# A change to a kernel

A Trainium2 kernel in raw Bass for eight cores. Each change is traced through the code before it is run; then its result is given, and at the end why.

## The inputs

From the reference program:

~~~python
kernel_name = 'mk_decoder_postln_d2_seqx_r8_21abf2'
~~~

The reference program's inputs, by name, type and shape, before any split over the cores:

~~~text
x: float32 [2, 512, 128]
ctx_768: float32 [2, 77, 96]
mask_1x1xSxS2_bk0: bool [1, 1, 512, 77]
L0_attn_ln_g: float32 [128]
L0_attn_ln_b: float32 [128]
L0_attn_Wq: float32 [128, 128]
L0_attn_bq: float32 [128]
L0_attn_Wk: float32 [128, 128]
L0_attn_bk: float32 [128]
L0_attn_Wv: float32 [128, 128]
L0_attn_bv: float32 [128]
L0_attn_Wo: float32 [128, 128]
L0_attn_bo: float32 [128]
L0_xattn_ln_gamma: float32 [128]
L0_xattn_ln_beta: float32 [128]
L0_xattn_Wq: float32 [128, 1024]
L0_xattn_Wkv: float32 [96, 2048]
L0_xattn_Wo: float32 [1024, 128]
L0_xattn_bo: float32 [128]
L0_ffn_shared_w1: float32 [512, 128]
L0_ffn_shared_b1: float32 [512]
L0_ffn_shared_w2: float32 [128, 512]
L0_ffn_shared_b2: float32 [128]
L0_ffn_router_w: float32 [8, 128]
L0_ffn_router_b: float32 [8]
L0_ffn_spec_w1: float32 [8, 512, 128]
L0_ffn_spec_b1: float32 [8, 512]
L0_ffn_spec_w2: float32 [8, 128, 512]
L0_ffn_spec_b2: float32 [8, 128]
L1_attn_ln_w: float32 [128]
L1_attn_ln_b: float32 [128]
L1_attn_Wq: float32 [128, 128]
L1_attn_Wk: float32 [128, 128]
L1_attn_Wv: float32 [128, 256]
L1_attn_Wb: float32 [128, 4]
L1_attn_o_norm_w: float32 [64]
L1_attn_Wo: float32 [256, 128]
L1_xattn_Wq: float32 [128, 128]
L1_xattn_bq: float32 [128]
L1_xattn_Wk: float32 [96, 128]
L1_xattn_bk: float32 [128]
L1_xattn_Wv: float32 [96, 128]
L1_xattn_bv: float32 [128]
L1_xattn_Wo: float32 [128, 128]
L1_xattn_bo: float32 [128]
L1_xattn_ln_gamma: float32 [128]
L1_xattn_ln_beta: float32 [128]
L1_ffn_gate_w: float32 [8, 128]
L1_ffn_expert_gate: float32 [8, 352, 128]
L1_ffn_expert_up: float32 [8, 352, 128]
L1_ffn_expert_down: float32 [8, 128, 352]
L1_ffn_shared_gate: float32 [352, 128]
L1_ffn_shared_up: float32 [352, 128]
L1_ffn_shared_down: float32 [128, 352]
~~~

## The kernel

This version passes the check below. Parts that the changes do not touch are left out, as marked.

~~~python
import numpy as np
import concourse.bass as bass
from concourse import mybir
from contextlib import ExitStack
FP = mybir.dt.float32
U32 = mybir.dt.uint32
I32 = mybir.dt.int32
U8 = mybir.dt.uint8
F16 = mybir.dt.float16
BF16 = mybir.dt.bfloat16
ALU = mybir.AluOpType
ACT = mybir.ActivationFunctionType
AX = mybir.AxisListType
CORES = 8
P = 128
B, S, D = 2, 512, 128
HT = S // P
OT = HT - 1
CTX, CD = 77, 96
XH, XD = 16, 64
XI = XH * XD
UH = XH // 2
UC = UH // 2
UNITS = 2 * HT
LAG = 3
E = 8
NE = E + 1
F0 = 512
C0 = F0 // P
# ... lines 30 to 32 left out
GH, GK, GV = 4, 32, 64
CH = 32
# ... lines 35 to 38 left out
EH = 16
EP = EH * CTX
EK = (EP + P - 1) // P
XP = XH // 2
# ... lines 43 to 52 stand in the diff
Y_HEAD = (4, 7)
MAGIC = float(0x5F3759DF)
# ... lines 55 to 62 left out
RTOT = _o
TABS = [("head8", 128), ("low_incl", CH), ("low16", CH), ("ehead", EH),
# ... lines 65 to 70 left out
TTOT = _o
def program(nc, a):
    ctx = ExitStack()
    with ctx:
        def sb(name, shape, dt=FP):
            return ctx.enter_context(nc.sbuf_tensor(name, shape, dt))
        def sem(name):
            return ctx.enter_context(nc.semaphore(name))
        ps = ctx.enter_context(nc.psum_tensor("ps", [P, 8, 512], FP))
        ident = sb("ident", [P, P])
        tabs = sb("tabs", [P, TTOT])
        cols = sb("cols", [P, len(COLS)])
        valid = sb("valid", [P, HT])
        rows = sb("rows", [P, RTOT])
        spread = sb("spread", [CTX, EK * P])
# ... lines 86 to 100 left out
        we = sb("we", [P, 2, 128])
        wekv = sb("wekv", [CD, 256])
        def tab(n):
            return tabs[:, TOFF[n][0]:TOFF[n][0] + TOFF[n][1]]
# ... lines 105 to 111 left out
        pre = sb("pre", [P, HT, D])
        bn6 = sb("bn6", [P, B * HT, 6])
        bn2 = sb("bn2", [P, B * HT, 2])
        rt = sb("rt", [P, 3, 64])
# ... lines 116 to 139 left out
        FW = GU + C1 * D
        FROOM = NE * FW
        FSLOTS = 5
        ARENA = FROOM + 8064 + FSLOTS * FW
        arena = sb("arena", [P, ARENA])
        cut = Carve(arena, 0, ARENA)
        a_oth, a_zo, a_xdT = cut(HT, D), cut(HT, D), cut(S)
        a_q, a_prod, a_th, a_o = cut(S), cut(S), cut(S), cut(S)
        a_v = a_prod
        a_end = cut.at
# ... lines 150 to 156 stand in the diff
        b_vo = cut(XK, P)
        b_pT = cut(XK, P)
        b_end = cut.at
        fw = arena[:, 0:FROOM].bitcast(F16).rearrange("p (s e f) -> p s e f", s=2, e=NE)
        cut = Carve(arena, FROOM, ARENA)
        hp = cut(2 * 2 * C0 * 512 // 2).bitcast(F16).rearrange("p (a s c n) -> p a s c n", a=2, s=2, n=512)
        cut = Carve(arena, FROOM, ARENA)
# ... lines 164 to 175 left out
        d_end = cut.at
        assert max(b_end, d_end) <= ARENA - FSLOTS * FW
        f_stage = Carve(arena, ARENA - FSLOTS * FW, ARENA)(FSLOTS, FW)
        cut = Carve(arena, max(b_end, FROOM + 4096), ARENA - FSLOTS * FW)
        xs = cut(S).bitcast(F16).rearrange("p (s n) -> p s n", s=2)
# ... lines 181 to 188 stand in the diff
        inv_back = inv_a.rearrange("p (j a m) -> p a m j", a=2, m=NM)
        d_T = wx[:, 0:3 * S].rearrange("p (w n) -> p w n", w=3)
        d_wT = wx[:, 3 * S:3 * S + P]
# ... lines 192 to 201 stand in the diff
        f_xs = flat[:, 3072:3072 + P].bitcast(F16).rearrange("p (s n) -> p s n", s=2)
        c_stage = [flat[:, 2 * F0 * k:2 * F0 * (k + 1)] for k in range(4)] + [f_stage[:, k, 0:2 * F0] for k in range(FSLOTS)]
        sems = {}
        def s(name):
            if name not in sems:
                sems[name] = sem(name)
            return sems[name]
# ... lines 209 to 236 left out
        def need(eng, *names):
            for n in names:
                if n in LATER_NAMES:
                    eng.wait_ge(s("in_later"), 16 * len(LATER))
                elif n in BEHIND_NAMES:
                    eng.wait_ge(s("in_behind"), 16 * len(BEHIND))
                else:
                    eng.wait_ge(s("in_" + n), 16)
        A, AD, X, F, G, EX, H = range(7)
# ... lines 246 to 251 left out
        def unit(u):
            o = UH * CTX * (u % 2)
            return b_s[:, u // 2 % 3, o:o + UH * CTX].rearrange("p (h k) -> p h k", k=CTX)
        def vT(p, k):
            o = XW * p + P * (k - p)
            return b_vT[:, o:o + P]
        def per_head(u, at):
            o = at + UH * (u % 6)
            return sm[:, o:o + UH]
        IN_B = 6
# ... lines 262 to 276 left out
        B_MAX, B_SUM, B_RS = 0, 208, 448
# ... lines 278 to 318 left out
        def _(pool):
# ... lines 320 to 326 stand in the diff
            def root(n, v, y, rows=P):
                pool.wait_ge(s("v_ready"), roots[0] + 1)
# ... lines 329 to 342 stand in the diff
            pool.wait_ge(s("c_acc"), NE - 1 + HT)
# ... lines 344 to 347 left out
            nc.gpsimd.memset(e_kT[:, EP:EK * P], 0.0).then_inc(s("d_zero"), 1)
            pool.wait_ge(s("d_pair"), 2)
            nc.gpsimd.tensor_tensor(k_root, k_sq, plus_half[:, 0:1].to_broadcast([P, NM]), ALU.pow).then_inc(
# ... lines 351 to 360 left out
            nc.gpsimd.tensor_tensor(wdo[:, :, :], wdo[:, :, :],
                                    col("d_on").unsqueeze(1).to_broadcast([P, 2, 128]), ALU.mult).then_inc(
                s("d_wdo"), 1)
            pool.wait_ge(s("e_side"), 1)
            nc.gpsimd.tensor_tensor(e_kT[:, 0:EP].rearrange("p (h k) -> p h k", k=CTX),
                                    e_k1[:, :].unsqueeze(1).to_broadcast([P, EH, CTX]),
                                    tab("ehead").unsqueeze(2).to_broadcast([P, EH, CTX]),
                                    ALU.mult).then_inc(s("e_kT"), 1)
# ... lines 369 to 375 stand in the diff
                nc.gpsimd.tensor_tensor(fw[:, 1, e, :], f_stage[:, e % FSLOTS, :], fw[:, 0, e, :],
                                        ALU.subtract).then_inc(s("f_split_pool"), 1)
            for e in range(BY_DVE_F, NE - 1):
                f_low_part(e)
            root(GH, rt[:, 0, 0:GH], rt[:, 2, 0:GH])
# ... lines 381 to 391 left out
        def _(act):
            def turn(use, g=None, b=None, dst=None, w=S):
                act.wait_ge(s("turned"), use + 1)
                kw = {}
                if g:
                    kw["scale"] = col(g)
                if b:
                    kw["bias"] = col(b)
                nc.scalar.activation(xT[:, 0:w] if dst is None else dst, ps[:, TURN_BANK[use], 0:w], ACT.Identity,
                                     **kw).then_inc(s("xT_ready"), 1)
            def high_c(e):
                act.wait_ge(s("in_stage%d" % e), 16)
                nc.scalar.activation(cw[:, 0, e, :], c_stage[e], ACT.Copy, scale=WS).then_inc(
                    s("c_whigh"), 1)
            def high_f(e):
                act.wait_ge(s("in_stage%d" % (len(c_stage) - FSLOTS + e % FSLOTS)), 16 * (e // FSLOTS + 2))
                nc.scalar.activation(fw[:, 0, e, :], f_stage[:, e % FSLOTS, :], ACT.Copy, scale=WS).then_inc(
                    s("f_whigh"), 1)
            def scale_f(e):
                act.wait_ge(s("f_whigh"), e + 1)
                stage = f_stage[:, e % FSLOTS, :]
                nc.scalar.activation(stage, stage, ACT.Copy, scale=WS).then_inc(s("f_scaled"), 1)
# ... lines 414 to 417 left out
            need(act, "cols")
            turn(A, "a_g", "a_b")
            turn(AD, "a_g", None, a_xdT)
            act.wait_ge(s("a_q_ps"), 1)
            nc.scalar.activation(a_q, ps[:, 0, :], ACT.Identity, bias=col("a_bq")).then_inc(s("a_q"), 1)
            act.wait_ge(s("a_gap"), 1)
# ... lines 424 to 443 stand in the diff
                    q = slice(XD * k, XD * k + XD)
                    ins = nc.scalar.activation(
                        b_vT.rearrange("p (c n) -> p c n", n=XZ)[q, 4 * g:4 * g + 4, CTX * k:CTX * k + CTX],
# ... lines 447 to 465 stand in the diff
                    ins = nc.scalar.activation(unit(u)[:, j, :], score_ps(u)[:, j // UC, j % UC, :], ACT.Exp,
# ... lines 467 to 473 stand in the diff
                t = u // 2
                if 0 <= u < UNITS:
                    for k0, k1 in ([(0, 4)] if u % 2 == 0 else [(8, XK)]):
                        act.wait_ge(s("b_turn_ps"), 3 * t + (1 if k0 == 0 else 3))
                        nc.scalar.activation(b_pT[:, k0:k1, :],
                                             ps[:, 4, 0:P * (k1 - k0)].rearrange("p (c n) -> p c n", n=P),
                                             ACT.Copy).then_inc(s("b_pT_act"), 1)
                if 1 <= i <= UNITS:
                    b_exp(i - 1)
# ... lines 483 to 490 stand in the diff
                s("c_x_high"), 1)
            act.wait_ge(s("turned"), F + 1)
            nc.scalar.activation(xs[:, 0, P * OT:S], ps[:, OWN_BANK, 0:P], ACT.Copy, scale=XS).then_inc(
                s("x_high"), 1)
            act.wait_ge(s("x_low"), 1)
            nc.scalar.activation(xT[:, 0:P * OT], ps[:, TURN_BANK[F], 0:P * OT], ACT.Copy)
            nc.scalar.activation(xT[:, P * OT:S], ps[:, OWN_BANK, 0:P], ACT.Copy).then_inc(s("xT_ready"), 1)
            need(act, "fb1")
            c_done(act, IN_B - 1)
            for g in range(NE):
                if g >= 2:
                    act.wait_ge(s("c_y"), g - 1)
                for c in range(C0 + 1):
                    if c < C0:
                        if g >= 2:
                            act.wait_ge(s("c_low"), C0 * (g - 2) + c + 1)
                        act.wait_ge(s("c_h_ps"), C0 * g + c + 1)
                        nc.scalar.activation(hid[:, g % 2, c, :], ps[:, c, :], ACT.Gelu_apprx_tanh,
                                             bias=fb1[:, g, c:c + 1], scale=1.0 / (XS * WS)).then_inc(s("c_h"), 1)
                    if c >= 1:
                        act.wait_ge(s("c_h"), C0 * g + c)
                        nc.scalar.activation(hp[:, g % 2, 0, c - 1, :], hid[:, g % 2, c - 1, :], ACT.Copy,
                                             scale=HS).then_inc(s("c_high"), 1)
# ... lines 514 to 535 left out
            nc.scalar.activation(beta.rearrange("p (b t h) -> p b t h", b=2, t=2), keys[:, :, :, GH * GK:KB], ACT.Tanh,
                                 scale=0.5).then_inc(s("d_tanh"), 1)
# ... lines 538 to 540 left out
            nc.scalar.activation(d_T[:, 0, 2 * P:S], ps[:, 6, 0:2 * P], ACT.Copy).then_inc(s("d_turn"), 1)
# ... lines 542 to 546 left out
            nc.scalar.activation(d_T[:, 2, P * OT:S], ps[:, 7, 3 * P:S], ACT.Copy).then_inc(s("d_turn"), 1)
# ... lines 548 to 552 left out
            for w in range(2):
                nc.scalar.activation(d_L.rearrange("p (h t) i -> p h t i", h=GH)[:, :, :, CH * w + HB:CH * w + CH],
                                     ps[:, 0:GH, :].rearrange("p h (t j) -> p h t j", t=HT)[:, :, :, HB:CH],
                                     ACT.Copy, scale=low_par[:, w:w + 1]).then_inc(s("d_lower"), 1)
# ... lines 557 to 560 left out
            nc.scalar.activation(d_P, ps[:, 0:GH, P * OT + 2 * CH:P * OT + 3 * CH], ACT.Copy).then_inc(s("d_pt"), 1)
            act.wait_ge(s("e_side_ps"), 1)
            nc.scalar.activation(e_k1[:, :], ps[:, 7, 256:256 + CTX], ACT.Copy).then_inc(s("e_side"), 1)
# ... lines 564 to 570 stand in the diff
            for t in range(HT):
                for h in range(GH):
                    ins = nc.scalar.activation(d_r[:, t, h, 0:GV], d_v[:, t, h, :], ACT.Copy,
                                               scale=k_root[:, GH * t + h:GH * t + h + 1])
                ins.then_inc(s("d_r"), 1)
            def first(t):
                act.wait_ge(s("d_first_ps"), t + 1)
                nc.scalar.activation(d_vb[:, t, :], ps[:, t, 0:GH * 96], ACT.Copy).then_inc(s("d_first_act"), 1)
            def taken(t):
                act.wait_ge(s("d_taken_ps"), t + 1)
                nc.scalar.activation(d_g[:, t, :], ps[:, R2_BANK[t], 0:GH * 96], ACT.Copy).then_inc(s("d_taken_act"), 1)
            def solved(t):
                act.wait_ge(s("d_uw_ps"), t + 1)
                nc.scalar.activation(d_uw[:, t].rearrange("p h w -> p (h w)"), ps[:, t, 0:GH * 96],
                                     ACT.Copy).then_inc(s("d_uw"), 1)
            def transition(n):
                act.wait_ge(s("d_mt"), n)
                nc.scalar.activation(d_m[:, n, :], ps[:, (n + 1) % 2, 384:384 + GK], ACT.Copy, scale=-1.0).then_inc(
                    s("d_m"), 1)
# ... lines 590 to 607 left out
            transition(11)
            solved(3)
            nc.scalar.activation(d_wo, ps[:, OT, 0:GH * 96].rearrange("p (h w) -> p h w", h=GH)[:, :, GV:96],
                                 ACT.Copy).then_inc(s("d_uw"), 1)
            transition(12)
# ... lines 613 to 620 stand in the diff
            for w in range(2):
                if w == 1:
# ... lines 623 to 626 left out
            nc.scalar.activation(d_oT, ps[:, 5, 0:2 * P].rearrange("p (w n) -> p w n", w=2), ACT.Copy).then_inc(
                s("d_oT"), 1)
            table(ACT.Exp)
            scale_f(8)
            turn(EX, w=P)
            act.wait_ge(s("e_qt_ps"), 1)
# ... lines 633 to 646 stand in the diff
            turn(H, w=P)
            def f_high(g):
# ... lines 649 to 651 left out
                nc.scalar.activation(f_hp[:, g % FS, 0], f_hid[:, g % FS], ACT.Copy).then_inc(s("f_high"), 1)
            for g in range(NE):
# ... lines 654 to 656 left out
                nc.scalar.activation(f_hid[:, g % FS].rearrange("p c n -> p (c n)"), ps[:, 2 + 2 * (g % 2), 0:C1 * P],
                                     ACT.Silu, scale=1.0 / (XS * WS)).then_inc(s("f_silu"), 1)
                if g == 0:
                    act.wait_ge(s("r_shift"), 1)
                    nc.scalar.activation(r_e(1), r_e(1), ACT.Tanh, scale=0.5).then_inc(s("r_tanh"), 1)
# ... lines 662 to 665 left out
        def _(dve):
            done = [0]
            def link(ins, between=None):
                done[0] += 1
                ins.then_inc(s("dve_chain"), 1)
                at = done[0]
                if between:
                    between()
                dve.wait_ge(s("dve_chain"), at)
# ... lines 675 to 696 left out
            def inv_sqrt_one(v, guard, op, n=P):
                V, half, part, w, y = (rt[0:n, 0, 32 + k:33 + k] for k in range(5))
# ... lines 699 to 783 left out
            def route_by_gap():
                at = which_ones(HT, r_l(0))
                top, half = r_top(HT), 0.5 / (WS * HS)
# ... lines 787 to 790 left out
            def route(eps, beside):
                L, Ex = r_l(1), r_e(1)
                den, total, inv, two, weight = (sm[:, o:o + n] for o, n in ((448, E), (300, 1), (308, 1), (312, 1),
                                                                         (316, 1)))
                den = den.unsqueeze(1)
# ... lines 796 to 845 left out
            nc.vector.tensor_tensor(pre[:, :, :], ps[:, 5, :].rearrange("p (t d) -> p t d", t=HT),
                                    pre[:, :, :], ALU.add).then_inc(s("a_yadd"), 1)
# ... lines 848 to 850 left out
            def split_c(e):
                c_high_done(dve, e)
                nc.vector.scalar_tensor_tensor(cw[:, 1, e, :], c_stage[e], WS, cw[:, 0, e, :], ALU.mult,
                                               ALU.subtract).then_inc(s("c_split"), 1)
            def b_add(t):
# ... lines 856 to 863 stand in the diff
                if u >= 0 and u % 2 == 1:
# ... lines 865 to 867 left out
                if i < UNITS:
                    dve.wait_ge(s("b_sc"), i + 1)
                    nc.vector.tensor_reduce(per_head(i, B_MAX).rearrange("p (b j) -> p b j", b=2), score_ps(i), AX.X,
                                            ALU.max, negate=True).then_inc(s("b_max"), 1)
                if i in BESIDE:
                    split_c(BESIDE[i])
                if 1 <= i <= UNITS:
# ... lines 875 to 880 stand in the diff
                    dve.wait_ge(s("b_yadd"), t)
                    ins = stats(pre, t - 1, t)
            link(ins)
            means(0, OT)
            apply(pre, res, root(rt[:, 2, 0:OT], nc.vector.tensor_scalar(rt[:, 0, 0:OT], bn2[:, 0:OT, 1], EPS, None,
# ... lines 886 to 896 left out
            low_x("x_high", 1, OWN_BANK, slice(P * OT, S), xs).then_inc(s("x_low"), 1)
# ... lines 898 to 908 left out
            def c_low(g):
                for c in range(C0):
                    dve.wait_ge(s("c_high"), C0 * g + c + 1)
                    nc.vector.scalar_tensor_tensor(hp[:, g % 2, 1, c, :], hid[:, g % 2, c, :], HS,
                                                   hp[:, g % 2, 0, c, :], ALU.mult,
                                                   ALU.subtract).then_inc(s("c_low"), 1)
            def split_f(e):
                dve.wait_ge(s("f_whigh"), e + 1)
                nc.vector.scalar_tensor_tensor(fw[:, 1, e, :], f_stage[:, e % FSLOTS, :], WS, fw[:, 0, e, :], ALU.mult,
# ... lines 918 to 924 stand in the diff
                                                    accum_out=K_SQ))
                nc.vector.tensor_scalar(K_SQ, K_SQ, 1e-24, None, ALU.max).then_inc(s("v_ready"), 1)
                roots[0] += 1
            def e_keys_scaled():
                dve.wait_ge(s("v_root"), roots[0])
                nc.vector.tensor_scalar(e_kv[:, 0:128], e_kv[:, 0:128], K_ROOT, None, ALU.mult).then_inc(s("e_kn"), 1)
# ... lines 931 to 1017 left out
            for sz in (2, 4, 8):
                g, step = HB // (2 * sz), 2 * sz * (CH + 1)
                parts = 2 if sz == 8 else 1
# ... lines 1021 to 1096 left out
            for h in range(GH):
                link(nc.vector.scalar_tensor_tensor(pre[:, OT, :], ps[:, Y_HEAD[h % 2], P * (h // 2):P * (h // 2) + P],
                                                    yy[:, h:h + 1], pre[:, OT, :], ALU.mult, ALU.add))
            norm_own()
            qp, vv = ps[:, 1, 0:P], rt[:, 0, 48:49]
            dve.wait_ge(s("e_qsq"), 1)
            yy = root_one(vv, 1e-24, ALU.max)
# ... lines 1104 to 1117 stand in the diff
            y = root_one(bn2[:, OT, 1:2], EPS, ALU.add)
            link(nc.vector.scalar_tensor_tensor(pre[:, OT, :], z[:, OT, :], y, res[:, OT, :], ALU.mult, ALU.add))
            norm_own()
            dve.wait_ge(s("z_ready"), TILES_BEFORE[H] + 1)
            link(nc.vector.tensor_copy(pre[:, OT, :], res[:, OT, :]))
            low_x("x_high", 2, TURN_BANK[H], slice(0, P), f_xs).then_inc(s("x_low"), 1)
# ... lines 1124 to 1148 left out
        def _(pe):
            mm = nc.tensor.matmul
            def turn(use, src, tiles=range(HT)):
                for n, t in enumerate(tiles):
                    pe.wait_ge(s("z_ready"), TILES_BEFORE[use] + n + 1)
                    ins = nc.tensor.transpose(ps[:, TURN_BANK[use], 128 * n:128 * n + 128], src[:, t, :], ident[:, :])
                ins.then_inc(s("turned"), 1)
            def keep_warm(n, bank, w=512, at=0, start=True):
                for _ in range(n):
                    mm(ps[:, bank, at:at + w], warm[:, 0:128], warm[:, 0:w], start=start, stop=True,
                       skip_group_check=not start)
# ... lines 1160 to 1177 left out
            for g in range(2):
# ... lines 1179 to 1181 left out
                ins.then_inc(s("b_fold_ps"), 1)
# ... lines 1183 to 1189 left out
            for g in range(2):
# ... lines 1191 to 1193 left out
                ins.then_inc(s("b_fold_ps"), 1)
            pe.wait_ge(s("a_th"), 1)
            for g in range(2):
                if g == 1:
                    pe.wait_ge(s("b_fold"), B_FOLD["k"] + 2)
                for c in range(4 * g, 4 * g + 4):
                    o = XI + P * c
                    ins = mm(ps[:, (4, 7)[g], CTX * (c - 4 * g):CTX * (c - 4 * g + 1)], wxkv[:, o:o + P], ctxT[:, :],
# ... lines 1202 to 1213 stand in the diff
                    pe.wait_ge(s("a_yadd"), 1)
                for k in range(4 * g, min(4 * g + 4, XK)):
                    ps_k = ps[:, (3, 5, 4)[g], P * (k - 4 * g):P * (k - 4 * g) + P]
                    pairs = [p for p in range(XP) if k in over(p)]
# ... lines 1218 to 1228 stand in the diff
                if u >= 2:
# ... lines 1230 to 1236 stand in the diff
                    bank = 2 * (u % 2) + b
                    o = UC * CTX * (2 * half + b)
                    mm(ps[:, bank, 0:UC * CTX], ident_b[:, :],
                       mask_b[:, t, :].unsqueeze(1).to_broadcast([P, UC, CTX]), start=True, stop=False,
                       skip_group_check=True)
# ... lines 1242 to 1244 left out
            def b_turn_p(t, k0, k1, bank):
                for k in range(k0, k1):
                    w = min(P, XH * CTX - P * k)
                    ins = nc.tensor.transpose(ps[0:w, bank, P * (k - k0):P * (k - k0) + P],
                                              b_s[:, t % 3, P * k:P * k + w], ident[:, :])
                ins.then_inc(s("b_turn_ps"), 1)
# ... lines 1251 to 1256 stand in the diff
                    if t >= 1:
                        pe.wait_ge(s("b_pT_act"), 2 * t)
# ... lines 1259 to 1265 left out
            def b_project(t):
                if t >= 2:
                    pe.wait_ge(s("b_yadd"), t - 1)
                for k in range(XK):
# ... lines 1270 to 1275 stand in the diff
                    w = min(P, XH * CTX - P * k)
                    ins = mm(ps[:, Y_BANK[t], 0:128], b_pT[0:w, k, :], b_vo[0:w, k, :], start=(k == 0),
# ... lines 1278 to 1310 left out
            def c_hidden(g):
# ... lines 1312 to 1314 left out
                for c in range(C0):
                    if g == 0 and c == 2:
                        logits(0, 6)
                    if g >= 1:
                        pe.wait_ge(s("c_h"), C0 * (g - 1) + c + 1)
# ... lines 1320 to 1325 left out
            def c_out(g):
                if g >= 2:
                    pe.wait_ge(s("c_acc"), g - 1)
                def part(c, t, out, first):
                    for i, (p, q) in enumerate(PASSES):
                        ins = mm(out,
                                 hp[:, g % 2, p, c, 128 * t:128 * t + 128],
                                 cw[:, q, g, F0 + D * c:F0 + D * c + D],
                                 start=(first and i == 0), stop=(c == C0 - 1 and i == 2), skip_group_check=True)
                    return ins
                if g < NE - 1:
                    for c in range(C0):
                        pe.wait_ge(s("c_low"), C0 * g + c + 1)
                        for t in range(HT):
# ... lines 1340 to 1349 stand in the diff
                    c_hidden(g)
                if g >= 1:
# ... lines 1352 to 1394 left out
            nc.tensor.transpose(ps[:, 7, 3 * P:S], d_raw[:, HT, :], ident[:, :]).then_inc(s("d_turn_ps"), 1)
# ... lines 1396 to 1409 left out
            keep_warm(W[19], 3)
            nc.tensor.transpose(ps[:, 7, 256:256 + CTX], e_kv[:, 0:128], ident[0:CTX, 0:CTX]).then_inc(
                s("e_side_ps"), 1)
            pe.wait_ge(s("d_vsilu"), 1)
            for n, (k0, k1) in enumerate(VG):
# ... lines 1415 to 1422 stand in the diff
            pe.wait_ge(s("d_lower"), 2)
            def in_pairs(out, left, right, heads, start, stop):
                for h in heads:
                    for c in range(CT // 2):
                        q = slice(2 * CH * c, 2 * CH * c + 2 * CH)
                        ins = mm(out[q, 96 * h:96 * h + 96], left(h)[q, :], right[q, 96 * h:96 * h + 96],
                                 start=start(h), stop=stop, tile_position=(2 * CH * c, 2 * CH * c),
                                 skip_group_check=True)
# ... lines 1431 to 1456 left out
            def d_new(n):
                t, c = divmod(n, CT)
                q, o = slice(CH * c, CH * c + CH), GV * (n // len(SB))
                for h in range(GH):
                    ins = mm(ps[GK * h:GK * h + GK, SB[n % len(SB)], o:o + GV], d_kq[q, t, h, :], d_uw[q, t, h, 0:GV],
                             start=(n < len(SB)), stop=(n == 0), tile_position=(CH * c, GK * h),
                             skip_group_check=True)
                return ins
            def transition(n):
                t, c = divmod(n, CT)
                q = slice(CH * c, CH * c + CH)
                for h in range(GH):
                    ins = mm(ps[GK * h:GK * h + GK, (n + 1) % 2, 384:384 + GK], d_uw[q, t, h, GV:96],
                             d_kq[q, t, h, :], start=True, stop=True, tile_position=(CH * c, GK * h))
                ins.then_inc(s("d_mt"), 1)
            def d_against_state(n):
                c = n - CT * OT
                for w, side in enumerate((d_wT[:, CH * c:CH * c + CH], d_T[:, 2, CH * n:CH * n + CH])):
                    for h in range(GH):
                        k = slice(GK * h, GK * h + GK)
                        ins = mm(ps[CH * c:CH * c + CH, h, GV * w:GV * w + GV], side[k, :], d_S[k, n, :],
                                 start=(w == 0), stop=(w == 0), tile_position=(GK * h, CH * c),
                                 skip_group_check=True)
# ... lines 1480 to 1559 left out
            for h in range(GH):
                for c in range(CT):
                    q = slice(CH * c, CH * c + CH)
                    ins = mm(ps[q, h, GV:2 * GV], d_P[q, h, :], d_uw[q, OT, h, 0:GV], start=False, stop=True,
                             tile_position=(CH * c, CH * c), skip_group_check=True)
# ... lines 1565 to 1582 left out
            turn(EX, res, (OT,))
            pe.wait_ge(s("xT_ready"), EX + 1)
            mm(ps[:, 1, 0:P], xT[:, 0:P], we[:, 0, :], start=False, stop=True).then_inc(s("e_qt_ps"), 1)
            keep_warm(W[12], 6)
            pe.wait_ge(s("e_qs"), 1)
# ... lines 1588 to 1611 stand in the diff
            def f_hidden(g):
# ... lines 1613 to 1645 left out
def tables():
# ... lines 1647 to 1657 left out
    vm = (r[:, None] // CTX == h[None, :]) & (r[:, None] < EP)
    t["vmask"] = vm.reshape(EK, P, 144).transpose(1, 0, 2).reshape(P, EK * 144)
    tabs = np.concatenate([np.asarray(t[n], np.float32) for n, _ in TABS], 1)
    spread = (np.arange(CTX)[:, None] == r[None, :] % CTX) & (r[None, :] < EP)
    return tabs, spread.astype(np.float32)
def kernel(**inputs):
# ... lines 1664 to 1666 left out
    tabs, spread = tables()
# ... lines 1668 to 1702 left out
    for core in range(CORES):
        b, own = divmod(core, HT)
        after = P * (own + 1)
# ... lines 1706 to 1719 left out
~~~

## The check

Each version is built for the chip and then run in the instruction-level simulator with its race detector on. The run must end, and the outputs must be finite and agree with the reference within bounds. A version can fail by a data race, a semaphore race, a deadlock, NaN or inf, wrong values, a read of memory that it has not written, or a refusal by the build. The simulator fills memory that was never written with NaN and refuses most reads of bytes that still belong to an earlier tile. The race detector takes semaphore waits and drains, with what follows from them, as order. Queue order serves between TensorE's matmuls and transposes, except in the row-tile case below; on another engine it does not order a compute instruction's write after an earlier compute instruction's read, whatever the distance. It also counts as data races, when nothing orders them, two engines on one PSUM bank and 32-partition quadrant, reads included; two matmuls from different row tiles of one tiling mode into one bank and quadrant; and two Pool instructions in which different Q7 cores both read or both write the same 16 partitions, the cores being counted from each operand's start partition. A wait on an engine's compute instruction covers its earlier compute instructions. Most reads of SBUF or PSUM bytes last written under another tensor's name are refused, padding included.

## Change 1, to the kernel above

~~~diff
--- before.py
+++ after.py
@@ -43,10 +43,10 @@
 XK = (XH * CTX + P - 1) // P
 XW = 3 * P
 XZ = XW + 2 * CTX - P
-B_FOLD = {"k": 0, "qT": 2, "vT": 4, "z": 6, "vo": 9}
+B_FOLD = {"k": 0, "qT": 2, "vT": 4, "z": 6, "vo": 10}
 KQ = HT + 1
 KB = GH * GK + GH
-W = (28, 2, 4, 14, 8, 22, 4, 1, 19, 3, 3, 12, 8, 3, 17, 3, 0, 5, 2, 0, 3, 2, 4, 4, 3)
+W = (19, 2, 4, 5, 3, 18, 4, 1, 19, 3, 3, 12, 8, 3, 17, 3, 0, 5, 2, 0, 3, 2, 4, 3, 3, 6)
 XS, WS, HS = 2.0 ** 10, 2.0 ** 6, 2.0 ** 4
 PASSES = ((0, 0), (0, 1), (1, 0))
 X_PASSES = ((0, 0), (1, 0), (0, 1))
@@ -150,7 +150,7 @@
         cut = Carve(arena, 0, ARENA)
         b_s = cut(3, XH * CTX)
         assert cut.at >= a_end
-        b_kT = cut(XP, 2, CTX)
+        b_kT = cut(XP, CTX)
         b_qT = cut(XP, P)
         b_z = cut(XP * 2 * CTX)
         b_vT = cut(XP * XZ)
@@ -181,8 +181,8 @@
         flat = hid[:, :, :, :].rearrange("p a c n -> p (a c n)")
         cut = Carve(cwf, 0, NE * 2 * F0)
         d_m, d_X = cut(NC, GK), cut(NM, 2 * CH)
-        e_kT, e_vb, e_pT = cut(EK * P), cut(EK, 144), cut(EK, P)
-        e_qs, e_q, e_o, e_oT = cut(D), cut(P), cut(D), cut(P)
+        e_kT, e_vb, e_pT = cut(EK * P), cut(EK, P), cut(EK, P)
+        e_qs, e_q, e_den, e_oT = cut(D), cut(P), cut(P), cut(P)
         INV_A, INV_X, INV_T = (wx, 2048), (wx, 3072), (cwf, NE * 2 * F0 - 256)
         assert cut.at <= INV_T[1]
         inv_a, inv_x = wx[:, 2048:2048 + HB * CH], wx[:, 3072:3072 + HB * CH]
@@ -192,10 +192,12 @@
         d_g = flat[:, 0:HT * GH * 96].rearrange("p (t n) -> p t n", t=HT)
         d_L = flat[:, 2048:2048 + 2 * NM * CH].rearrange("p (m j) -> p m j", j=2 * CH)
         d_oT = wx[:, 3 * S + P:3 * S + 3 * P].rearrange("p (w n) -> p w n", w=2)
-        e_kv = sb("e_kv", [CTX, 272])
+        e_kv = sb("e_kv", [CTX, 256])
         e_k1 = sb("e_k1", [P, CTX])
         e_sq = sb("e_sq", [CTX, 128])
         VG = [(k, min(k + 3, EK)) for k in range(0, EK, 3)]
+        E_PLACE = {0: (3, 0), 3: (4, 0), 5: (5, 0), 8: (6, 0), 1: (0, 0), 6: (1, 0), 9: (2, 0), 2: (0, 1), 7: (1, 1), 4: (2, 1)}
+        E_POS = {k: n for n, k in enumerate((0, 3, 5, 8, 1, 2, 6, 7, 9, 4))}
         FS = 4
         f_hid = flat[:, 0:FS * C1 * P].rearrange("p (a c n) -> p a c n", a=FS, c=C1)
         f_hp = flat[:, FS * C1 * P:2 * FS * C1 * P].bitcast(F16).rearrange("p (a s c n) -> p a s c n", a=FS, s=2, c=C1)
@@ -320,7 +322,6 @@
             nc.gpsimd.memset(wscale[:, :], WS).then_inc(s("w_scale"), 1)
             nc.gpsimd.memset(minus_half[:, :], -0.5).then_inc(s("w_scale"), 1)
             nc.gpsimd.memset(plus_half[:, :], 0.5).then_inc(s("w_scale"), 1)
-            nc.gpsimd.memset(b_kT, 0.0).then_inc(s("b_zero"), 1)
             nc.gpsimd.memset(b_vT, 0.0).then_inc(s("b_zero"), 1)
             pool.wait_ge(s("w_scale"), 3)
             roots = [0]
@@ -329,14 +330,16 @@
                 roots[0] += 1
                 nc.gpsimd.tensor_tensor(y, v, minus_half[0:rows, 0:1].to_broadcast([rows, n]), ALU.pow).then_inc(
                     s("v_root"), 1)
-            def weigh(u):
+            def weigh(u, n=UH):
                 pool.wait_ge(s("b_rs"), u + 1)
-                nc.gpsimd.tensor_tensor(unit(u), unit(u), per_head(u, B_RS).unsqueeze(2).to_broadcast([P, UH, CTX]),
+                nc.gpsimd.tensor_tensor(unit(u)[:, 0:n, :], unit(u)[:, 0:n, :],
+                                        per_head(u, B_RS)[:, 0:n].unsqueeze(2).to_broadcast([P, n, CTX]),
                                         ALU.mult).then_inc(s("b_prob"), 1)
             for at in range(2):
                 root(HT, rt[:, 0, HT * at:HT * at + HT], rt[:, 2, HT * at:HT * at + HT])
-            for u in range(UNITS):
+            for u in range(UNITS - 1):
                 weigh(u)
+            weigh(UNITS - 1, UH // 2)
             root(OT, rt[:, 0, 0:OT], rt[:, 2, 0:OT])
             root(1, V_ONE, Y_ONE)
             root(1, K_SQ, K_ROOT, CTX)
@@ -369,7 +372,7 @@
             vm = tab("vmask").rearrange("p (k n) -> p k n", k=EK)
             for n, (k0, k1) in enumerate(VG):
                 pool.wait_ge(s("e_side"), n + 2)
-                nc.gpsimd.tensor_tensor(e_vb[:, k0:k1, :], e_vb[:, k0:k1, :], vm[:, k0:k1, :],
+                nc.gpsimd.tensor_tensor(e_vb[:, k0:k1, :], e_vb[:, k0:k1, :], vm[:, k0:k1, 0:P],
                                         ALU.mult).then_inc(s("e_vb"), 1)
             def f_low_part(e):
                 pool.wait_ge(s("f_scaled"), e - BY_DVE_F + 1)
@@ -424,20 +427,19 @@
             nc.scalar.activation(a_th, ps[:, 4, :], ACT.Tanh, scale=0.5 * 8.0 ** -0.5).then_inc(s("a_th"), 1)
             act.wait_ge(s("a_v_ps"), 1)
             nc.scalar.activation(a_v, ps[:, 3, :], ACT.Identity, bias=col("a_bv")).then_inc(s("a_v"), 1)
-            act.wait_ge(s("b_zero"), 2)
+            act.wait_ge(s("b_zero"), 1)
             for g in range(2):
                 act.wait_ge(s("b_fold_ps"), B_FOLD["k"] + g + 1)
                 for k in range(2):
                     q = slice(XD * k, XD * k + XD)
                     ins = nc.scalar.activation(
-                        b_kT[q, 4 * g:4 * g + 4, k, :],
+                        b_kT[q, 4 * g:4 * g + 4, :],
                         ps[q, 6 + g, 0:4 * CTX].rearrange("p (c n) -> p c n", c=4), ACT.Copy)
                 ins.then_inc(s("b_fold"), 1)
             for g in range(2):
                 act.wait_ge(s("b_fold_ps"), B_FOLD["qT"] + g + 1)
                 nc.scalar.activation(b_qT[:, 4 * g:4 * g + 4, :], ps[:, g, :].rearrange("p (c n) -> p c n", c=4),
                                      ACT.Copy).then_inc(s("b_fold"), 1)
-            high_c(0)
             for g in range(2):
                 act.wait_ge(s("b_fold_ps"), B_FOLD["vT"] + g + 1)
                 for k in range(2):
@@ -447,19 +449,19 @@
                         ps[q, (4, 7)[g], 0:4 * CTX].rearrange("p (c n) -> p c n", c=4), ACT.Copy)
                 ins.then_inc(s("b_fold"), 1)
             def b_keys(g):
-                n = 2 * CTX * min(3, XP - 3 * g)
-                o = 6 * CTX * g
                 act.wait_ge(s("b_fold_ps"), B_FOLD["z"] + g + 1)
-                nc.scalar.activation(b_z[:, o:o + n], ps[:, g, 0:n], ACT.Copy, scale=XD ** -0.5).then_inc(s("b_fold"), 1)
+                half, k = divmod(g, 2)
+                nc.scalar.activation(b_z.rearrange("p (c k n) -> p c k n", k=2, n=CTX)[:, 4 * half:4 * half + 4, k, :],
+                                     ps[:, half + 2 * k, 0:4 * CTX].rearrange("p (c n) -> p c n", n=CTX), ACT.Copy,
+                                     scale=XD ** -0.5).then_inc(s("b_fold"), 1)
             def b_out_values(g):
                 n = min(4, XK - 4 * g)
                 act.wait_ge(s("b_fold_ps"), B_FOLD["vo"] + g + 1)
                 nc.scalar.activation(b_vo[:, 4 * g:4 * g + n, :],
                                      ps[:, (3, 5, 4)[g], 0:P * n].rearrange("p (c n) -> p c n", c=n),
                                      ACT.Copy).then_inc(s("b_fold"), 1)
-            for g in range(3):
+            for g in range(4):
                 b_keys(g)
-            b_out_values(0)
             def b_exp(u):
                 act.wait_ge(s("b_max"), u + 1)
                 for j in range(UH):
@@ -467,7 +469,8 @@
                                                bias=per_head(u, B_MAX)[:, j:j + 1])
                 ins.then_inc(s("b_exp"), 1)
             turn(X, "x_g", "x_b")
-            for e in range(1, 3):
+            b_out_values(0)
+            for e in range(2):
                 high_c(e)
             for i in range(NI):
                 u = i - LAG
@@ -483,8 +486,8 @@
                 if i == 1:
                     for g in (1, 2):
                         b_out_values(g)
-                if 1 <= i < NE - 2:
-                    high_c(i + 2)
+                if 1 <= i < NE - 1:
+                    high_c(i + 1)
             table(ACT.Gelu_apprx_tanh)
             act.wait_ge(s("c_turned"), 1)
             nc.scalar.activation(xs[:, 0, 0:P * OT], ps[:, TURN_BANK[F], 0:P * OT], ACT.Copy, scale=XS).then_inc(
@@ -564,7 +567,7 @@
             for n, (k0, k1) in enumerate(VG):
                 act.wait_ge(s("e_side_ps"), n + 2)
                 nc.scalar.activation(e_vb[:, k0:k1, :],
-                                     ps[:, 4 + n % 2, 0:144 * (k1 - k0)].rearrange("p (k n) -> p k n", n=144),
+                                     ps[:, 4 + n % 2, 0:P * (k1 - k0)].rearrange("p (k n) -> p k n", n=P),
                                      ACT.Copy).then_inc(s("e_side"), 1)
             act.wait_ge(s("d_root"), 1)
             act.wait_ge(s("d_vsilu"), 1)
@@ -613,8 +616,8 @@
             transition(13)
             act.wait_ge(s("d_wT_ps"), 1)
             nc.scalar.activation(d_wT, ps[:, OT, 0:P], ACT.Copy).then_inc(s("d_wT"), 1)
+            transition(14)
             high_f(7)
-            transition(14)
             scale_f(7)
             high_f(8)
             act.wait_ge(s("d_o_ps"), 1)
@@ -633,14 +636,12 @@
             nc.scalar.activation(z[:, 0, :], ps[:, 1, 0:P], ACT.Square, accum_out=rt[:, 0, 48:49]).then_inc(s("e_qsq"), 1)
             act.wait_ge(s("e_q_ps"), 1)
             nc.scalar.activation(e_q, ps[:, 2, 0:P], ACT.Copy).then_inc(s("e_q"), 1)
-            for k in range(0, EK, 4):
-                w = min(4, EK - k)
-                act.wait_ge(s("e_sc"), k // 4 + 1)
-                nc.scalar.activation(e_pT[:, k:k + w, :].rearrange("p k n -> p (k n)"), ps[:, 3 + k // 4, 0:P * w],
-                                     ACT.Exp).then_inc(s("e_exp"), 1)
+            act.wait_ge(s("e_sc"), 1)
+            nc.scalar.activation(e_pT[:, 0:4, :], ps[:, 3:7, 0:P], ACT.Exp).then_inc(s("e_exp"), 1)
+            act.wait_ge(s("e_sc"), 2)
+            nc.scalar.activation(e_pT[:, 4:EK, :].rearrange("p (b k) n -> p b (k n)", b=3), ps[:, 0:3, 0:2 * P],
+                                 ACT.Exp).then_inc(s("e_exp"), 1)
             table(ACT.Silu)
-            act.wait_ge(s("e_oT_ps"), 1)
-            nc.scalar.activation(e_oT, ps[:, 7, 0:P], ACT.Copy).then_inc(s("e_oT"), 1)
             act.wait_ge(s("turned"), H + 1)
             nc.scalar.activation(f_xs[:, 0, :], ps[:, TURN_BANK[H], 0:P], ACT.Copy, scale=XS).then_inc(s("x_high"), 1)
             act.wait_ge(s("x_low"), 2)
@@ -856,8 +857,7 @@
                 dve.wait_ge(s("b_y"), t + 1)
                 nc.vector.tensor_tensor(pre[:, t, :], ps[:, Y_BANK[t], 0:128], pre[:, t, :], ALU.add).then_inc(
                     s("b_yadd"), 1)
-            split_c(0)
-            BESIDE = {0: 1, 1: 2, 3: 3, 5: 4, 7: 5}
+            BESIDE = {0: 0, 1: 1, 3: 2, 4: 3, 5: 4}
             for i in range(NI):
                 u = i - LAG
                 t = u // 2
@@ -875,6 +875,13 @@
                     dve.wait_ge(s("b_exp"), i)
                     link(nc.vector.tensor_reduce(per_head(i - 1, B_SUM), unit(i - 1), AX.X, ALU.add))
                     nc.vector.reciprocal(per_head(i - 1, B_RS), per_head(i - 1, B_SUM)).then_inc(s("b_rs"), 1)
+                if i == UNITS:
+                    dve.wait_ge(s("b_rs"), UNITS)
+                    q = slice(UH // 2, UH)
+                    nc.vector.tensor_tensor(unit(UNITS - 1)[:, q, :], unit(UNITS - 1)[:, q, :],
+                                            per_head(UNITS - 1, B_RS)[:, q].unsqueeze(2).to_broadcast([P, UH // 2, CTX]),
+                                            ALU.mult).then_inc(s("b_prob_dve"), 1)
+                    split_c(IN_B - 1)
                 if u >= 2 and u % 2 == 0:
                     b_add(t - 1)
                 if u >= 2 and u % 2 == 1:
@@ -918,7 +925,6 @@
                                                ALU.subtract).then_inc(s("f_split"), 1)
             def e_keys():
                 o = ROFF["e_bk"][0]
-                nc.vector.memset(e_kv[:, 256:272], 1.0)
                 dve.wait_ge(s("e_kv_ps"), 1)
                 link(nc.vector.tensor_tensor(e_kv[:, 0:256], ps[0:CTX, 7, 0:256], rows[0:CTX, o:o + 256], ALU.add))
                 link(nc.vector.scalar_tensor_tensor(e_sq[:, :], e_kv[:, 0:128], 1.0, e_kv[:, 0:128], ALU.mult, ALU.mult,
@@ -1104,14 +1110,12 @@
             nc.vector.tensor_scalar(e_qs, qp, yy, (D // EH) ** -0.5, ALU.mult, ALU.mult).then_inc(s("e_qs"), 1)
             nc.vector.tensor_tensor(pre[:, OT, :], qp, row("e_bo"), ALU.add).then_inc(s("e_base"), 1)
             link(nc.vector.tensor_tensor(res[:, OT, :], res[:, OT, :], row("e_b"), ALU.add))
+            dve.wait_ge(s("e_sum"), 1)
+            link(nc.vector.reciprocal(e_den, ps[:, 3, 0:P]))
             dve.wait_ge(s("e_pv"), 1)
-            den = rt[:, 0, 16:32]
-            link(nc.vector.reciprocal(den, ps[:, 6, 128:144]))
-            nc.vector.tensor_tensor(e_o.rearrange("p (h d) -> p h d", h=EH),
-                                    ps[:, 6, 0:128].rearrange("p (h d) -> p h d", h=EH),
-                                    den.unsqueeze(2).to_broadcast([P, EH, D // EH]), ALU.mult).then_inc(s("e_o"), 1)
+            nc.vector.tensor_tensor(e_oT, ps[:, 7, 0:P], e_den, ALU.mult).then_inc(s("e_oT"), 1)
             dve.wait_ge(s("e_y"), 1)
-            y = ps[:, 2, 256:384]
+            y = ps[:, 4, 0:P]
             link(nc.vector.bn_stats(bn6[:, OT, :], y))
             means(OT, HT)
             nc.vector.scalar_tensor_tensor(z[:, OT, :], y, bn2[:, OT, 0:1], row("e_g"), ALU.subtract, ALU.mult)
@@ -1202,12 +1206,14 @@
                              start=True, stop=True)
                 ins.then_inc(s("b_fold_ps"), 1)
             pe.wait_ge(s("b_fold"), B_FOLD["qT"] + 2)
-            for g in range(3):
-                for p in range(3 * g, min(3 * g + 3, XP)):
-                    o = 2 * CTX * (p - 3 * g)
-                    ins = mm(ps[:, g, o:o + 2 * CTX], b_qT[:, p, :], b_kT[:, p, :, :].rearrange("p a k -> p (a k)"),
-                             start=True, stop=True)
-                ins.then_inc(s("b_fold_ps"), 1)
+            for g in range(2):
+                for p in range(4 * g, 4 * g + 4):
+                    for k in range(2):
+                        q, o = slice(XD * k, XD * k + XD), CTX * (p - 4 * g)
+                        ins = mm(ps[:, g + 2 * k, o:o + CTX], b_qT[q, p, :], b_kT[q, p, :], start=True, stop=True,
+                                 tile_position=(XD * k, 0))
+                        if p == 4 * g + 3:
+                            ins.then_inc(s("b_fold_ps"), 1)
             def b_out_values(g):
                 pe.wait_ge(s("b_fold"), B_FOLD["vT"] + 2)
                 if g == 1:
@@ -1218,11 +1224,10 @@
                     for p in pairs:
                         ins = mm(ps_k, vT(p, k), wxo[:, p, :], start=(p == pairs[0]), stop=(p == pairs[-1]))
                 ins.then_inc(s("b_fold_ps"), 1)
+            turn(X, z)
             need(pe, "wxo")
+            pe.wait_ge(s("b_fold"), B_FOLD["z"] + 4)
             b_out_values(0)
-            keep_warm(W[1], 6)
-            turn(X, z)
-            keep_warm(W[2], 7)
             pe.wait_ge(s("xT_ready"), X + 1)
             def b_scores(u):
                 t, half = divmod(u, 2)
@@ -1230,7 +1235,7 @@
                     pe.wait_ge(s("b_exp"), u - 1)
                 if u == 0:
                     pe.wait_ge(s("b_mask"), 1)
-                    pe.wait_ge(s("b_fold"), B_FOLD["z"] + 3)
+                    pe.wait_ge(s("b_fold"), B_FOLD["z"] + 4)
                 if u == 1:
                     pe.wait_ge(s("b_fold"), B_FOLD["vo"] + 1)
                 for b in range(2):
@@ -1251,6 +1256,8 @@
             def b_turn_unit(u):
                 t = u // 2
                 pe.wait_ge(s("b_prob"), u + 1)
+                if u == UNITS - 1:
+                    pe.wait_ge(s("b_prob_dve"), 1)
                 if u == 0:
                     pe.wait_ge(s("b_fold"), B_FOLD["vo"] + 3)
                 if u % 2 == 0:
@@ -1270,6 +1277,9 @@
                     if k == 0:
                         pe.wait_ge(s("b_pT_act"), 2 * t + 1)
                     if k == 4:
+                        if t == OT - 1:
+                            pe.wait_ge(s("b_exp"), UNITS - 1)
+                            keep_warm(W[25], 0)
                         pe.wait_ge(s("b_pT_dve"), t + 1)
                     if k == 8:
                         pe.wait_ge(s("b_pT_act"), 2 * t + 2)
@@ -1340,10 +1350,14 @@
                             ins = part(c, t, ps[:, 4 + g % 2, 128 * t:128 * t + 128], t == 0 and c == 0)
                     ins.then_inc(s("c_y"), 1)
                 else:
+                    for c in range(2):
+                        pe.wait_ge(s("c_low"), C0 * g + c + 1)
+                        for t in range(HT):
+                            part(c, t, ps[:, t, 0:P], c == 0)
                     pe.wait_ge(s("c_low"), C0 * g + C0)
                     for t in range(HT):
-                        for c in range(C0):
-                            ins = part(c, t, ps[:, t, 0:P], c == 0)
+                        for c in range(2, C0):
+                            ins = part(c, t, ps[:, t, 0:P], False)
                         ins.then_inc(s("c_y"), 1)
             for g in range(NE + 1):
                 if g < NE:
@@ -1415,8 +1429,8 @@
                 if n >= 2:
                     pe.wait_ge(s("e_side"), n)
                 for k in range(k0, k1):
-                    ins = mm(ps[:, 4 + n % 2, 144 * (k - k0):144 * (k - k0) + 144],
-                             spread[:, 128 * k:128 * k + 128], e_kv[:, 128:272], start=True, stop=True)
+                    ins = mm(ps[:, 4 + n % 2, P * (k - k0):P * (k - k0) + P],
+                             spread[:, 128 * k:128 * k + 128], e_kv[:, 128:256], start=True, stop=True)
                 ins.then_inc(s("e_side_ps"), 1)
             keep_warm(W[8], 6)
             pe.wait_ge(s("d_pt"), 1)
@@ -1588,24 +1602,44 @@
             nc.tensor.transpose(ps[:, 2, 0:P], e_qs, ident[:, :]).then_inc(s("e_q_ps"), 1)
             pe.wait_ge(s("e_kT"), 1)
             pe.wait_ge(s("e_q"), 1)
-            for k in range(EK):
-                ins = mm(ps[:, 3 + k // 4, 128 * (k % 4):128 * (k % 4) + 128], e_kT[:, 128 * k:128 * k + 128], e_q,
-                         start=True, stop=True)
-                if k % 4 == 3 or k == EK - 1:
-                    ins.then_inc(s("e_sc"), 1)
+            def e_scores(k, rows, size):
+                bank, at = E_PLACE[k]
+                q = slice(rows, rows + size)
+                return mm(ps[:, bank, P * at:P * at + P], e_kT[q, P * k:P * k + P], e_q[q, :], start=True, stop=True,
+                          tile_position=(rows, 0))
+            for g, k in enumerate((0, 3, 5, 8)):
+                ins = e_scores(k, 32 * g, 32)
+            ins.then_inc(s("e_sc"), 1)
             pe.wait_ge(s("e_base"), 1)
-            mm(ps[:, 2, 256:384], ident[:, :], pre[:, OT, :], start=True, stop=False)
+            e_scores(1, 0, 32)
+            e_scores(6, 64, 32)
+            e_scores(9, 96, 32)
+            e_scores(2, 0, 64)
+            e_scores(7, 64, 64)
+            e_scores(4, 0, 128).then_inc(s("e_sc"), 1)
             pe.wait_ge(s("e_vb"), len(VG))
-            for k in range(EK):
-                if k % 4 == 0:
-                    pe.wait_ge(s("e_exp"), k // 4 + 1)
-                w = min(128, EP - 128 * k)
-                ins = mm(ps[:, 6, 0:144], e_pT[0:w, k, :], e_vb[0:w, k, :], start=(k == 0), stop=(k == EK - 1))
-            ins.then_inc(s("e_pv"), 1)
-            pe.wait_ge(s("e_o"), 1)
-            nc.tensor.transpose(ps[:, 7, 0:P], e_o, ident[:, :]).then_inc(s("e_oT_ps"), 1)
+            need(pe, "tabs")
+            masks = tab("vmask").rearrange("p (k n) -> p k n", k=EK)
+            def by_groups(out, values, parts, start, stop=False):
+                for g, k in parts:
+                    q = slice(32 * g, 32 * g + 32)
+                    ins = mm(out[q, :], values[:, k, q], e_pT[:, E_POS[k], :], start=start, stop=stop,
+                             tile_position=(0, 32 * g), skip_group_check=True)
+                return ins
+            FIRST, SECOND, THIRD = ((0, 0), (1, 3), (2, 5), (3, 8)), ((2, 4), (0, 1), (1, 2), (2, 6), (3, 7)), (
+                (0, 2), (1, 4), (2, 7), (3, 9))
+            sums, values = ps[:, 3, 0:P], ps[:, 7, 0:P]
+            pe.wait_ge(s("e_exp"), 1)
+            by_groups(sums, masks, FIRST, True)
+            by_groups(values, e_vb, FIRST, True)
+            pe.wait_ge(s("e_exp"), 2)
+            by_groups(sums, masks, SECOND, False)
+            by_groups(sums, masks, THIRD, False, True).then_inc(s("e_sum"), 1)
+            by_groups(values, e_vb, SECOND, False)
+            by_groups(values, e_vb, THIRD, False, True).then_inc(s("e_pv"), 1)
+            mm(ps[:, 4, 0:P], ident[:, :], pre[:, OT, :], start=True, stop=False)
             pe.wait_ge(s("e_oT"), 1)
-            mm(ps[:, 2, 256:384], e_oT, we[:, 1, :], start=False, stop=True).then_inc(s("e_y"), 1)
+            mm(ps[:, 4, 0:P], e_oT, we[:, 1, :], start=False, stop=True).then_inc(s("e_y"), 1)
             keep_warm(W[14], 6)
             turn(H, res, (OT,))
             keep_warm(W[15], 6)
~~~

### Trace

1. The hunks in order.
- Constants: `B_FOLD["vo"]` 9→10. `W` gains a 26th entry.
- `b_kT` loses its pair axis.
- `e_kv`, `e_vb` lose 16 columns. `e_o` becomes `e_den`. `E_PLACE` and `E_POS` are new.
- Pool: the `b_kT` memset is dropped, and the last `weigh` covers 4 heads.
- ACT: `b_zero` 1, four `b_keys`, `high_c` regrouped, `transition(14)` before `high_f(7)`, exps in two groups.
- DVE: `BESIDE` altered, new `b_prob_dve`, `split_c(5)` at i=8, e normalisation on transposed values.
- PE: z by row tiles into banks 0-3, `turn(X)` before `b_out_values(0)`, warm matmuls in bank 0, last `c_out` split by c, and e scores, sums and values tiled.

2. Fold counts. `b_fold_ps` receives k 2, qT 2, vT 2, z 4, vo 3, so z starts at 6 and vo at 10. PE increments at p=4g+3 for k=0, then for k=1, so the order is (g,k)=(0,0),(0,1),(1,0),(1,1). `half, k = divmod(g, 2)` follows that order and reads bank `half + 2 * k`, which equals PE's `g + 2 * k`. Counts and banks agree.

3. Do the two row tiles share a bank? k=0 (rows 0-63) writes banks 0 and 1. k=1 (rows 64-127) writes banks 2 and 3. They never meet. `b_kT` is now written on both partition halves, so the dropped memset leaves no unwritten read, and `act.wait_ge(s("b_zero"), 1)` covers `b_vT`.

4. `b_out_values(0)` rewrites bank 3, which `b_keys(3)` reads. `pe.wait_ge(s("b_fold"), B_FOLD["z"] + 4)` closes that. `turn(X, z)` now runs before the vT+2 wait. Could its bank be 4 or 7, which ACT is folding? The old `keep_warm(W[2],7)` right after the turn would have destroyed a bank 7 result, so 7 is excluded. The value of `TURN_BANK[X]` is left out, so bank 4 stays unsettled.

5. Arena. b_end = 3696+616+1024+1232+3280+1280+1280 = 12408, 616 less than before. `xs` still starts no lower than b_end. `hp` may cover more of `b_vo`, but ACT writes `hp` after `c_h_ps`, which follows PE's reads of `b_vo` on the in-order PE queue.

6. Split unit 7. Pool scales heads 0-3 and DVE heads 4-7, which are disjoint bytes. DVE waits `b_rs` 8, which its own reciprocal at i=8 has just raised. PE turns unit 7 after `b_prob` 8 and `b_prob_dve` 1. Closed.

7. `high_c`: experts 0 and 1 first, then i=1..7 gives 2..8, all nine. The DVE splits are 0,1,2,3,4 at i=0,1,3,4,5 and 5 at i=8. Each needs an ACT iteration no later than its own (split 4 at i=5 needs ACT i=3). No cycle is seen.

8. `keep_warm(W[25], 0)` sends six matmuls to bank 0 after `b_exp` ≥ 7, so unit 6 (banks 0 and 1) has been exponentiated, and its max was taken before that. ACT reaches `b_exp(6)` at i=7, before the i=8 copy that the same projection needs at k=8, so the wait can be met.

9. The last `c_out`, g = NE-1 = 8, C0 = 4. Before the change, PE waited `c_low` ≥ 36 and then wrote `ps[:, t, 0:P]`, t=0..3. Now:
`for c in range(2): pe.wait_ge(s("c_low"), C0 * g + c + 1)` followed by `part(c, t, ps[:, t, 0:P], c == 0)` for all four t.
For c=0 the wait is `c_low` ≥ 33, and banks 0, 1, 2 and 3 are then all written.

10. Who still reads those banks? ACT runs `nc.scalar.activation(hid[:, g % 2, c, :], ps[:, c, :], ACT.Gelu_apprx_tanh, ...)`, which for g=8 reads banks 0..3, holding the hidden pre-activations. Its order is gelu(0); gelu(1), high(0); gelu(2), high(1); gelu(3), high(2); high(3). `c_high` reaches 33 at high(0).

11. What does `c_low` = 33 prove? DVE waits `c_high` ≥ 33 and then makes the low part of chunk 0. The chain covers gelu(0) and gelu(1) only. Gelu(2) and gelu(3) come after high(0) on ACT, and nothing in that chain waits for them. PE's first pass at t=2 therefore writes bank 2 with start=True while gelu(2) may not have read columns 0-127. At t=3 bank 3 is exposed in the same way.

12. Could another edge close it? `c_hidden(8)` filled banks 2 and 3 behind `c_h` values up to 4·7+3+1 = 32, which are the gelus of g=7. `c_out(7)` waits `c_low` up to 32, also g=7. In `c_out(8)`, `c_acc` ≥ 7 concerns sums of earlier experts. The next wait, `c_low` ≥ 34 at c=1, comes after all four banks were written and proves gelu(2) at most. Lines 1352 to 1394 are left out, but the old wait for 36 made any separate wait for the last gelus needless, and the diff adds none.

13. Is the read perhaps harmless? The Trainium skill's PSUM page says that a TensorE write beside a ScalarE read in one bank and quadrant is a collision, and start=True overwrites. The pair is both a same-byte hazard and a bank conflict. Timing may let ACT win or lose, but the detector counts order only.

14. The e section. Scores put row 0 in banks 3 and 0, row 32 in 4, row 64 in 5 and 1, row 96 in 6 and 2. Later entries in banks 0 and 1 keep the same row start, and k=4 uses all rows in bank 2. The groups cover heads 0-15: for example k=2 holds heads 3 and 4, in groups 0 and 1, and k=7 heads 11-13, in groups 2 and 3. `E_POS` agrees with the two exp copies. Padding columns of `e_kT` are zero and masked in both sums. Bank 3 is rewritten only after `e_exp` 1, and banks 1 and 2 after `e_base` and `e_q`. Nothing breaks there.

15. Weighing. The strongest finding is the last `c_out`: PE's writes to banks 2 and 3 after `c_low` 33, against ACT's gelu reads of chunks 2 and 3, with no printed edge. It exists in the order itself, whatever the timing. The unknown turn bank is a lesser doubt of the same kind. Wrong values could follow, but the detector should report the unordered pair first. The forecast is a data race.

Verdict before the run: it fails with a data race (chance of passing: 7 in 100).

### Result

The version failed with a data race.

~~~text
PsumBankConflict: PSUM bank conflict (core 0): PE WRITE(ps) and the earlier Activation READ(ps) both use PSUM bank 2, partitions 0-31, and nothing orders them: the earlier instruction is Activation instruction #184 and engine PE is only synchronized with Activation instructions through #183.
Prior Instruction I-550 : ACT Activation wait:S[c_h_ps]>=35 out=[dt.float32@hid_set+1024:[[4096, 128], [1, 512]]] in=[dt.float32@ps_set+1024:[[4096, 128], [1, 512]], dt.float32@fb1_set+34:[[36, 128], [1, 1]], 0.0000152587890625, 0] func=ActivationFunctionType.Gelu_apprx_tanh  update:S[c_h]++1
Current Instruction I-2420 :  PE Matmult out=[dt.float32@ps_set+1024:[[4096, 128], [1, 128]]] in=[dt.float16@cwf_set+8704:[[18432, 128], [1, 128]], dt.float16@arena_set+20992:[[48384, 128], [1, 128]]] start_tensor_calc=True stop_tensor_calc=False tile_size=(128, 128) tile_position=(0, 0) 
~~~

## Trying a fix

Step 11 of the trace found this. I-550 is the gelu of chunk 2 for g=8 (`c_h_ps` 35), Activation #184. I-2420 is PE's first write to bank 2, ordered only through #183. Bank 3 is equally exposed. Each first write needs its bank's own gelu count.

~~~diff
--- before.py
+++ after.py
@@ -1354,4 +1354,6 @@
                         pe.wait_ge(s("c_low"), C0 * g + c + 1)
                         for t in range(HT):
+                            if c == 0:
+                                pe.wait_ge(s("c_h"), C0 * g + t + 1)
                             part(c, t, ps[:, t, 0:P], c == 0)
                     pe.wait_ge(s("c_low"), C0 * g + C0)
~~~

Gelu t of g=8 raises `c_h` to 33+t, so waits for 33 to 36 put each first write after the read of its bank. Those gelus need only `c_hidden(8)`, which PE has already issued, so no cycle arises. Chunks 0 and 1 still run before `c_low` 36. The remaining risk is a fault in the reworked e section, hidden so far; its banks, head groups and exp positions recount correctly, which makes a pass likely. Chance of passing: 88 in 100.

The patched version passed the check.

The run confirms that the wait clears the conflict; the patched version was not run on a chip. It cures the fault. It gives up only the unsafe overlap of the first writes to banks 2 and 3 with their gelus, and the c = 1 pass queues behind those waits. "Those gelus need only `c_hidden(8)`" is false: for g=8 they also wait for `c_y` 7 and `c_low` 25 to 28. No other place needs mending.

## Why change 1 failed

Two engines on one PSUM bank and quadrant need an order: the check states it, and so does the Trainium skill's PSUM page. Before the change `c_low` at 36 implied high(3), which follows gelu(3) on ACT.

A chip has the same unguarded order. If the accesses overlap, the page gives a collision error and wrong reads, and an early start=True write replaces the pre-activations. That outcome was not run.

The trace in hindsight. Steps 9 to 11 decided it and hold.

Step 5 is false in "`hp` may cover more of `b_vo`". `hp` is fixed at FROOM and `b_vo` moved down by 616. The message's fp16 row of 48384 gives ARENA 24192, hence FW 1152 and FROOM 10368. `hp` then covers 760 columns of `b_vo` instead of all 1280.

Step 4 left `TURN_BANK[X]` open, on a left-out line. The patched version keeps that code and passed, so the check finds no conflict there. Step 12 rested partly on left-out lines 1352 to 1394, and the message confirms its conclusion.

To carry over. When one wait for the last chunk is split into per-chunk waits, recheck every bank that the first pass writes: the old final wait may also have ordered another engine's reads of the later banks.
